# Layer 0, VectorE stream: the per-block epilogue is split into single links and interleaved with the score, transpose-remainder and edge-mask work of each step

A Trainium2 kernel in raw Bass, reviewed for correctness before it was run.

## The reference

~~~python
import numpy as np
import jax
import jax.numpy as jnp
def _softmax(x, axis=-1):
    return jax.nn.softmax(x, axis=axis)
def _gelu(x):
    return jax.nn.gelu(x, approximate=True)
def _silu(x):
    return jax.nn.silu(x)
def _sigmoid(x):
    return jax.nn.sigmoid(x)
def _layernorm(x, axis=-1, eps=1e-05):
    m = jnp.mean(x, axis=axis, keepdims=True)
    v = jnp.var(x, axis=axis, keepdims=True)
    return (x - m) / jnp.sqrt(v + eps)
def _scatter_add(tgt, idx, src, axis=0):
    return tgt.at[idx].add(src)
def _segment_sum(src, seg, n):
    return jax.ops.segment_sum(src, seg, n)
kernel_name = 'mk_adj_resnorm_d2_adj_r2_a22813'
def setup_inputs(seed: int=0):
    np.random.seed(seed)
    _w = jnp.asarray
    def _rec_inputs():
        import jax
        import jax.numpy as jnp
        _gk = jax.random.key(seed)
        x = -0.0005963 + 1.001 * jax.random.normal(jax.random.fold_in(_gk, 1), (2048, 256), jnp.float32)
        _a = jax.random.bernoulli(jax.random.fold_in(_gk, 2), 0.00390625, (2048, 2048))
        _af = _a.astype(jnp.float32)
        adj = _af
        return (x, adj)
    x, adj = _rec_inputs()
    def _L0_gnn_setup():
        import jax, jax.numpy as jnp
        import numpy as np
        N = 3072
        D_IN = 256
        D_OUT = 256
        DENSITY = 0.005
        key = jax.random.key(seed)
        ks = jax.random.split(key, 12)
        x = jax.random.normal(ks[0], (N, D_IN), dtype=jnp.float32)
        adj_a = (jax.random.uniform(ks[1], (N, N)) < DENSITY).astype(jnp.float32)
        adj_b = (jax.random.uniform(ks[2], (N, N)) < DENSITY).astype(jnp.float32)
        W_sa = jax.random.normal(ks[3], (D_IN, D_OUT), dtype=jnp.float32) * (1.414 / np.sqrt(D_IN + D_OUT))
        a_sa = jax.random.normal(ks[4], (1, 2 * D_OUT), dtype=jnp.float32) * (1.414 / np.sqrt(1 + 2 * D_OUT))
        stdv = 1.0 / np.sqrt(D_OUT)
        W_gcnb = jax.random.uniform(ks[5], (D_IN, D_OUT), minval=-stdv, maxval=stdv, dtype=jnp.float32)
        b_gcnb = jax.random.uniform(ks[6], (D_OUT,), minval=-stdv, maxval=stdv, dtype=jnp.float32)
        s = 1.0 / np.sqrt(2 * D_IN)
        Wa = jax.random.uniform(ks[7], (1, 2 * D_IN), minval=-s, maxval=s, dtype=jnp.float32)
        ba = jax.random.uniform(ks[8], (1,), minval=-s, maxval=s, dtype=jnp.float32)
        Wb = jax.random.uniform(ks[9], (1, 2 * D_IN), minval=-s, maxval=s, dtype=jnp.float32)
        bb = jax.random.uniform(ks[10], (1,), minval=-s, maxval=s, dtype=jnp.float32)
        return {'x': x, 'adj_a': adj_a, 'adj_b': adj_b, 'W_sa': W_sa, 'a_sa': a_sa, 'W_gcnb': W_gcnb, 'b_gcnb': b_gcnb, 'Wa': Wa, 'ba': ba, 'Wb': Wb, 'bb': bb}
    _L0_gnn_all = _L0_gnn_setup()
    _L0_gnn_in = {k: v for k, v in _L0_gnn_all.items() if k in ('W_sa', 'a_sa', 'W_gcnb', 'b_gcnb', 'Wa', 'ba', 'Wb', 'bb')}
    del _L0_gnn_all
    def _L1_gnn_setup():
        import jax, jax.numpy as jnp
        import numpy as np
        N = 1024
        HID = 256
        H = 8
        key = jax.random.key(seed)
        ks = jax.random.split(key, 8)
        x = jax.random.normal(ks[0], (N, HID), dtype=jnp.float32)
        sp = jax.random.normal(ks[1], (N, N), dtype=jnp.float32)
        zero_mask = jax.random.uniform(ks[2], (N, N)) < 0.2
        spatial_encoding = jnp.where(zero_mask, 0.0, sp)
        edge_encoding = jax.random.normal(ks[3], (N, N), dtype=jnp.float32)
        s = 1.0 / np.sqrt(HID)
        Wq = jax.random.normal(ks[4], (HID, HID * H), dtype=jnp.float32) * s
        Wk = jax.random.normal(ks[5], (HID, HID * H), dtype=jnp.float32) * s
        Wv = jax.random.normal(ks[6], (HID, HID * H), dtype=jnp.float32) * s
        Wout = jax.random.normal(ks[7], (HID * H, HID), dtype=jnp.float32) * (1.0 / np.sqrt(HID * H))
        return {'x': x, 'spatial_encoding': spatial_encoding, 'edge_encoding': edge_encoding, 'Wq': Wq, 'Wk': Wk, 'Wv': Wv, 'Wout': Wout}
    _L1_gnn_all = _L1_gnn_setup()
    _L1_gnn_in = {k: v for k, v in _L1_gnn_all.items() if k in ('Wq', 'Wk', 'Wv', 'Wout')}
    del _L1_gnn_all
    return {'x': x, 'adj': adj, 'L0_gnn_W_sa': _L0_gnn_in['W_sa'], 'L0_gnn_a_sa': _L0_gnn_in['a_sa'], 'L0_gnn_W_gcnb': _L0_gnn_in['W_gcnb'], 'L0_gnn_b_gcnb': _L0_gnn_in['b_gcnb'], 'L0_gnn_Wa': _L0_gnn_in['Wa'], 'L0_gnn_ba': _L0_gnn_in['ba'], 'L0_gnn_Wb': _L0_gnn_in['Wb'], 'L0_gnn_bb': _L0_gnn_in['bb'], 'L1_gnn_Wq': _L1_gnn_in['Wq'], 'L1_gnn_Wk': _L1_gnn_in['Wk'], 'L1_gnn_Wv': _L1_gnn_in['Wv'], 'L1_gnn_Wout': _L1_gnn_in['Wout']}
def reference(x, adj, L0_gnn_W_sa, L0_gnn_a_sa, L0_gnn_W_gcnb, L0_gnn_b_gcnb, L0_gnn_Wa, L0_gnn_ba, L0_gnn_Wb, L0_gnn_bb, L1_gnn_Wq, L1_gnn_Wk, L1_gnn_Wv, L1_gnn_Wout):
    import jax
    import jax.numpy as jnp
    def _L0_gnn_ref(x, adj_a, adj_b, W_sa, a_sa, W_gcnb, b_gcnb, Wa, ba, Wb, bb):
        import jax, jax.numpy as jnp
        import numpy as np
        N = 3072
        D_IN = 256
        D_OUT = 256
        DENSITY = 0.005
        type_sum_a = adj_a @ x
        type_sum_b = adj_b @ x
        attn_a = jax.nn.sigmoid(jnp.concatenate([type_sum_a, x], axis=1) @ Wa.T + ba)
        attn_b = jax.nn.sigmoid(jnp.concatenate([type_sum_b, x], axis=1) @ Wb.T + bb)
        h = x @ W_sa
        Hd = h.shape[1]
        s_left = h @ a_sa[0, :Hd]
        s_right = h @ a_sa[0, Hd:]
        scores = s_left[:, None] + s_right[None, :]
        e = jnp.where(adj_a != 0, jnp.exp(-jax.nn.leaky_relu(scores, 0.01)), 0.0)
        attn = e / (jnp.sum(e, axis=1, keepdims=True) + 1e-05)
        x_a = attn @ h
        x_b = adj_b @ (x @ W_gcnb) + b_gcnb
        return jax.nn.sigmoid(attn_a * x_a + attn_b * x_b)
    def _L1_gnn_ref(x, spatial_encoding, edge_encoding, Wq, Wk, Wv, Wout):
        import jax, jax.numpy as jnp
        import numpy as np
        N = 1024
        HID = 256
        H = 8
        n, d = x.shape
        h = Wq.shape[1] // d
        scale = d ** (-0.5)
        q = (x @ Wq).reshape(h, n, d)
        k = (x @ Wk).reshape(h, n, d)
        v = (x @ Wv).reshape(h, n, d)
        a = jnp.einsum('hnd,hmd->hnm', q, k) * scale
        a = a + spatial_encoding + edge_encoding
        mask = spatial_encoding == 0.0
        a = jnp.where(mask, -1000000.0, a)
        a = jax.nn.softmax(a, axis=-1)
        a = jnp.where(mask, 0.0, a)
        out = jnp.einsum('hnm,hmd->hnd', a, v)
        out = out.transpose(1, 0, 2).reshape(n, h * d)
        return out @ Wout
    x = _layernorm(x + _L0_gnn_ref(x, adj, adj, L0_gnn_W_sa, L0_gnn_a_sa, L0_gnn_W_gcnb, L0_gnn_b_gcnb, L0_gnn_Wa, L0_gnn_ba, L0_gnn_Wb, L0_gnn_bb), axis=-1)
    x = _layernorm(x + _L1_gnn_ref(x, adj, adj, L1_gnn_Wq, L1_gnn_Wk, L1_gnn_Wv, L1_gnn_Wout), axis=-1)
    return x
_drawn_inputs = setup_inputs
def setup_inputs(seed=0):
    import zlib
    import numpy as np
    out = dict(_drawn_inputs(seed))
    spreads = {}
    factors = {'L0_gnn_b_gcnb': 8.0}
    for name, (base, spread) in spreads.items():
        noise = np.random.default_rng([zlib.crc32(name.encode()), seed]).standard_normal(out[name].shape)
        drawn = base * np.exp(spread * noise) if base else spread * noise
        out[name] = jnp.asarray(drawn.astype(out[name].dtype))
    for name, factor in factors.items():
        out[name] = (out[name] * factor).astype(out[name].dtype)
    return out
~~~

## The kernel before

This version passed the check below.

Parts that the change does not touch are left out, as marked.

~~~python
import concourse.bass as bass
from concourse import mybir
from contextlib import ExitStack
P = 128
BANK = 512
BIG = float(2 ** 100)
REF_MASK = -1.0e6
LOWEST = -3.0e38
def gnn_two_layers(nc, x, adj, w_sa, a_sa, w_gcnb, b_gcnb, wa, ba, wb, bb, wq, wk, wv, wout, out):
    f32, f32r = mybir.dt.float32, mybir.dt.float32r
    ALU, ACT, AX = mybir.AluOpType, mybir.ActivationFunctionType, mybir.AxisListType
    N, D = x.shape
    HEADS = wq.shape[1] // D
    C = HEADS
    R = N // C
    KT = D // P
    RC = R // P
    NT = N // P
    QCH = N // BANK
    LN_EPS = 1e-5
    bias_d = nc.dram_tensor("bias_scratch", (NT, P, N), f32, kind="Internal").ap()
    x1_d = nc.dram_tensor("x1_scratch", (P, NT * D), f32, kind="Internal").ap()
    x1t_d = nc.dram_tensor("x1t_scratch", (P, KT, N), f32, kind="Internal").ap()
    whole = ExitStack()
    with whole:
        bank = [whole.enter_context(nc.psum_tensor(f"bank{i}", [P, BANK], f32)) for i in range(8)]
        def keep(name, shape, dt=f32):
            return whole.enter_context(nc.sbuf_tensor(name, shape, dt))
# ... lines 29 to 32 left out
def layer0(nc, g):
    f32, f32r, ALU, ACT = g["f32"], g["f32r"], g["ALU"], g["ACT"]
    N, D, C, RC, KT, NT, QCH = (g[k] for k in ("N", "D", "C", "RC", "KT", "NT", "QCH"))
    bank, ident, masked_count = g["bank"], g["ident"], g["masked_count"]
    GW = D + 2
    HW = D + 1
    RING = 4
    JP = NT // 2
    TURN = 2 * JP
    IB = RC * P
    ADDS = 4
    LEAST = -8872.0
    LINKS = 14
    ctx = ExitStack()
    with ctx:
        def sb(name, shape, dt=f32):
            return ctx.enter_context(nc.sbuf_tensor("l0_" + name, shape, dt))
        def sem(name):
            return ctx.enter_context(nc.semaphore("l0_" + name))
# ... lines 52 to 96 left out
        XT_SLOTS = KT * RC * 2
# ... lines 98 to 100 left out
        SLOTS = GATE0 + 1
# ... lines 102 to 107 left out
        class Turn:
            def __init__(self, kind, it):
                self.kind, self.it = kind, it
            def live(self, back):
                return {"first": back >= 0, "loop": True, "drain": back < 0}[self.kind]
            def step(self, s, lag):
                return s - lag if self.live(s - lag) else None
            def block(self, s, at):
                b, m = divmod(s - at, JP)
                return b if m == 0 and self.live(b) else None
            def n(self, per_step, k):
                return self.it * (per_step * TURN) + k
            def blocks(self, per_block, k):
                return self.it * (per_block * 2) + k
        def turns(eng, body):
# ... lines 123 to 131 left out
        def _(sp):
            xv = g["x"].rearrange("(rc p c) d -> p rc c d", rc=RC, p=P)
            for i in (0, 2):
                rc, ch = divmod(i, 2)
                sp.dma_start(xn[:, rc, 4 * ch:4 * ch + 4, :], xv[:, rc, 4 * ch:4 * ch + 4, :]).then_inc(in_x[i], 16)
            sp.dma_start(proj[:, :, 0:D], g["w_gcnb"].rearrange("(k p) n -> p k n", p=P)).then_inc(in_w, 16)
            sp.dma_start(proj[:, :, GW:GW + D], g["w_sa"].rearrange("(k p) n -> p k n", p=P)).then_inc(in_w, 16)
# ... lines 139 to 159 left out
            sp.dma_start(g["x1t_d"], xt[:]).then_inc(stored, 16)
            sp.wait_ge(x1_ready, C)
            sp.dma_start(g["x1_d"], xn[:].rearrange("p r c d -> p (r c d)")).then_inc(stored, 16)
            sp.wait_ge(stored, 32)
            for rc in range(RC):
                sp.wait_ge(bias_stored[rc], 16 * C)
        @block.gpsimd
        def _(pool):
# ... lines 168 to 171 left out
            def body(turn, steps):
                for s in range(steps):
                    if (e := turn.step(s, 2)) is not None:
                        wait(pool, et_hi_ready, turn.n(1, e + 1))
                        wait(pool, h_done, turn.n(1, e + 1 - RING))
                        nc.gpsimd.tensor_tensor(et_lo[e % RING][:], edge[e % RING][:], et_hi[e % RING][:].bitcast(f32),
                                                ALU.subtract).then_inc(et_lo_ready, 1)
                    part, rc = s % ADDS, s // ADDS % RC
                    rc = 1 - rc
                    if (c := turn.block(s, ADDS * (rc + 1) + part)) is not None:
                        wait(pool, counted, turn.blocks(RC, c * RC + rc + 1))
                        cols = slice(C // ADDS * part, C // ADDS * (part + 1))
                        src = adj_n[c % 2][:, rc, :].rearrange("p (r c) -> p c r", c=C)[:, cols, :]
                        nc.gpsimd.tensor_tensor(bias_t[rc][:, cols, :], bias_t[rc][:, cols, :], src, ALU.add).then_inc(bias_added, 1)
            turns(pool, body)
        @block.tensor
        def _(pe):
# ... lines 189 to 228 left out
            def products(s, acc, t_hi, t_lo, m_hi, m_lo, done):
                jp = s % JP
                for jj in range(2):
                    j = 2 * jp + jj
                    for rc in range(RC):
                        o, rows = bank[acc + rc][:, 0:GW], slice(rc * P, (rc + 1) * P)
                        first, end = jp == 0 and jj == 0, jp == JP - 1 and jj == 1
                        nc.tensor.matmul(o, t_hi[s % RING][:, jj, rows], m_hi[:, j, :], start=first, stop=False)
                        nc.tensor.matmul(o, t_hi[s % RING][:, jj, rows], m_lo[:, j, :], start=False, stop=False)
                        last = nc.tensor.matmul(o, t_lo[s % RING][:, jj, rows], m_hi[:, j, :], start=False, stop=end)
                last.then_inc(done, 1)
            def body(turn, steps):
                for s in range(steps):
                    if (t := turn.step(s, 0)) is not None:
                        par, jp = divmod(t, JP)
                        if jp == 0:
                            pe.wait_ge(adj_in[par], turn.it * 16 + 16)
                        wait(pe, e_masked, turn.n(1, t - 3))
                        for jj in range(2):
                            for rc in range(RC):
                                j = 2 * jp + jj
                                last = nc.tensor.transpose(bank[4 + t % 4][:, (jj * RC + rc) * P:(jj * RC + rc + 1) * P],
                                                           adj_n[par][:, rc, j * P:(j + 1) * P], ident[:])
                        last.then_inc(t_full, 1)
                    if (t := turn.step(s, 4)) is not None:
                        wait(pe, et_lo_ready, turn.n(1, t + 1))
                        if t % JP == 0:
                            wait(pe, ph_copied, turn.blocks(1, t // JP))
                        products(t, 2, et_hi, et_lo, h_hi, h_lo, h_done)
                    if (t := turn.step(s, 2)) is not None:
                        wait(pe, at_lo_ready, turn.n(1, t + 1))
                        if t % JP == 0:
                            wait(pe, pg_copied, turn.blocks(1, t // JP))
                        products(t, 0, at_hi, at_lo, g_hi, g_lo, g_done)
            turns(pe, body)
            pe.wait_ge(x1_ready, C)
            for n, (kt, rc, ch) in enumerate(xt_order()):
                for i in range(4):
                    last = nc.tensor.transpose(bank[n][:, i * P:(i + 1) * P], xn[:, rc, 4 * ch + i, kt * P:(kt + 1) * P], ident[:])
                last.then_inc(x1t_full, 1)
        @block.scalar
        def _(act):
            xv = g["x"].rearrange("(rc p c) d -> p rc c d", rc=RC, p=P)
            for i in (1, 3):
                rc, ch = divmod(i, 2)
                act.dma_start(xn[:, rc, 4 * ch:4 * ch + 4, :], xv[:, rc, 4 * ch:4 * ch + 4, :]).then_inc(in_x[i], 16)
            act.dma_start(a_bc, g["a_sa"].partition_broadcast(P)).then_inc(in_small, 16)
            for i, w in enumerate((g["wa"], g["wb"])):
                col = w.rearrange("o (s k p) -> p s k o", s=2, p=P)
                act.dma_start(proj[:, :, D + i:D + i + 1], col[:, 0], allow_slow_non_contiguous=True).then_inc(in_small, 16)
                act.dma_start(gate_x[:, :, i:i + 1], col[:, 1], allow_slow_non_contiguous=True).then_inc(in_small, 16)
            act.dma_start(b_bc[:], g["b_gcnb"].partition_broadcast(P)).then_inc(in_small, 16)
            for i, b in enumerate((g["ba"], g["bb"])):
                act.dma_start(gate_b[:, i:i + 1], b.partition_broadcast(P)).then_inc(in_small, 16)
            for s in range(PROJ0, LEFT0):
                j, which = divmod(s - PROJ0, 2)
                act.wait_ge(slot_full, s + 1)
                if which == 0:
                    nc.scalar.copy(g_hi[:, j, :], slot_bank[s][:, 0:GW]).then_inc(slot_hi, 1)
                else:
                    nc.scalar.copy(h_hi[:, j, 0:D], slot_bank[s][:, 0:D]).then_inc(slot_hi, 1)
            def body(turn, steps):
                def mixed_at(c, k):
                    return turn.blocks(LINKS, c * LINKS + k)
                for s in range(steps):
                    if (c := turn.block(s, 10)) is not None:
                        act.wait_ge(g_done, turn.n(1, (c + 1) * JP))
                        wait(act, mixed, mixed_at(c - 1, 8))
                        nc.scalar.copy(pg[:, 0, :], bank[0][:, 0:GW])
                        nc.scalar.copy(pg[:, 1, :], bank[1][:, 0:GW]).then_inc(pg_copied, 1)
                    if (c := turn.block(s, 12)) is not None:
                        act.wait_ge(h_done, turn.n(1, (c + 1) * JP))
                        nc.scalar.copy(ph[:, 0, :], bank[2][:, 0:GW])
                        nc.scalar.copy(ph[:, 1, :], bank[3][:, 0:GW]).then_inc(ph_copied, 1)
                    if (e := turn.step(s, 0)) is not None:
                        act.wait_ge(leaky_ready, turn.n(1, e + 1))
                        nc.scalar.activation(edge[e % RING][:], edge[e % RING][:], ACT.Exp, scale=-1.0).then_inc(exp_ready, 1)
                    if (t := turn.step(s, 0)) is not None:
                        act.wait_ge(t_full, turn.n(1, t + 1))
                        wait(act, g_done, turn.n(1, t + 1 - RING))
                        nc.scalar.copy(at_hi[t % RING][:], bank[4 + t % 4][:].rearrange("p (j i) -> p j i", j=2)).then_inc(at_hi_ready, 1)
                    if (e := turn.step(s, 2)) is not None:
                        act.wait_ge(e_masked, turn.n(1, e + 1))
                        wait(act, h_done, turn.n(1, e + 1 - RING))
                        nc.scalar.copy(et_hi[e % RING][:], edge[e % RING][:]).then_inc(et_hi_ready, 1)
                    for rc, at in ((0, 3), (1, 7)):
                        if (c := turn.block(s, at)) is not None:
                            act.wait_ge(mask_ready, turn.blocks(RC, c * RC + rc + 1))
                            tile = turn.it * (2 * RC) + c * RC + rc
                            nc.scalar.activation(count_junk[:], bias_t[rc][:].rearrange("p c r -> p (c r)"), ACT.Copy, scale=-1.0 / BIG,
                                                 accum_out=masked_count[:, bass.ds(tile, 1)]).then_inc(counted, 1)
                            act.wait_ge(counted, turn.blocks(RC, c * RC + rc + 1))
                    if (c := turn.block(s, 13)) is not None:
                        act.wait_ge(mixed, mixed_at(c, 1))
                        nc.scalar.activation(gates[:, 1], gates[:, 0], ACT.Tanh, scale=0.5).then_inc(gate_tanh, 1)
                    if (c := turn.block(s, 14)) is not None:
                        act.wait_ge(mixed, mixed_at(c, 8))
                        nc.scalar.activation(mix[:, 1], mix[:, 0], ACT.Tanh, scale=0.5).then_inc(mix_tanh, 1)
                    if (c := turn.block(s, 17)) is not None:
                        act.wait_ge(mixed, mixed_at(c, 13))
                        nc.scalar.activation(rstd[:, 1, :], rstd[:, 0, :], ACT.Sqrt).then_inc(std_ready, 1)
            turns(act, body)
            for n in range(0, XT_SLOTS, 2):
                act.wait_ge(x1t_full, n + 1)
                nc.scalar.copy(xt_dst(xt, *xt_order()[n]), bank[n][:].rearrange("x (c p) -> x c p", c=4)).then_inc(x1t_ready, 1)
        @block.vector
        def _(dve):
            nc.vector.memset(ones[:], 1.0)
            nc.vector.memset(h_lo[:].bitcast(f32), 0.0)
            nc.vector.memset(h_hi[:, :, D + 1:GW].bitcast(f32), 0.0)
            nc.vector.memset(h_hi[:, :, D:D + 1].bitcast(f32), 1.0)
            for s, (kt, rc, ch) in enumerate(xt_order()):
                dve.wait_ge(slot_full, s + 1)
                nc.vector.tensor_copy(xt_dst(xt, kt, rc, ch), slot_bank[s][:].rearrange("x (c p) -> x c p", c=4)).then_inc(slot_free, 1)
            dve.wait_ge(in_w, 32)
            dve.wait_ge(in_small, 128)
            for kt in range(KT):
                for o, dst in ((0, wl[:, kt, :]), (D, proj[:, kt, GW + D:GW + D + 1])):
                    nc.vector.tensor_tensor_reduce(out=junk[:], in0=proj[:, kt, GW:GW + D], in1=a_bc[:, o:o + D], scale=1.0,
                                                   scalar=0.0, op0=ALU.mult, op1=ALU.add, accum_out=dst).then_inc(wl_ready, 1)
                    dve.wait_ge(wl_ready, 2 * kt + (o > 0) + 1)
            for kt in range(KT):
                nc.vector.tensor_scalar(wl_rep[:, kt, :], ones[:], wl[:, kt, :], None, ALU.mult).then_inc(wl_done, 1)
            for s in range(PROJ0, LEFT0):
                j, which = divmod(s - PROJ0, 2)
                dve.wait_ge(slot_hi, s - PROJ0 + 1)
                if which == 0:
                    nc.vector.tensor_tensor(g_lo[:, j, :], slot_bank[s][:, 0:GW], g_hi[:, j, :].bitcast(f32), ALU.subtract).then_inc(slot_free, 1)
                else:
                    nc.vector.tensor_copy(s_right[:, j:j + 1], slot_bank[s][:, D:D + 1])
                    nc.vector.tensor_tensor(h_lo[:, j, 0:D], slot_bank[s][:, 0:D], h_hi[:, j, 0:D].bitcast(f32), ALU.subtract).then_inc(slot_free, 1)
            for q in range(QCH):
                s = LEFT0 + q
                dve.wait_ge(slot_full, s + 1)
                rc, half = divmod(q, 2)
                nc.vector.tensor_copy(s_left[:, :, rc, half * 64:half * 64 + 64],
                                      slot_bank[s][:].rearrange("x (p c) -> x c p", c=C)).then_inc(slot_free, 1)
            dve.wait_ge(slot_full, SLOTS)
            nc.vector.tensor_tensor(gate_xi[:, :, :], slot_bank[SLOTS - 1][:, 0:2 * NT].rearrange("p (t o) -> p t o", o=2),
                                    gate_b[:].rearrange("p (u o) -> p u o", u=1).broadcast_to((P, NT, 2)), ALU.add).then_inc(slot_free, 1)
            dve.wait_ge(slot_free, SLOTS)
            def body(turn, steps):
                def leaky(t):
                    par, jp = divmod(t, JP)
                    r = t % RING
                    wait(dve, et_lo_ready, turn.n(1, t + 1 - RING))
                    for jj in range(2):
                        j = 2 * jp + jj
                        row = s_left[:, bass.ds(turn.it * 2 + par, 1)].rearrange("x o r p -> x (o r p)")
                        last = nc.vector.tensor_scalar(edge[r][:, jj, :], row, s_right[:, j:j + 1], LEAST, ALU.add, ALU.max)
                    last.then_inc(z_ready, 1)
                    dve.wait_ge(z_ready, turn.n(1, t + 1))
                    nc.vector.scalar_tensor_tensor(out=edge[r][:], in0=edge[r][:], scalar=0.01, in1=edge[r][:],
                                                   op0=ALU.mult, op1=ALU.max).then_inc(leaky_ready, 1)
                def transposed(t):
                    r, tr = t % RING, bank[4 + t % 4][:].rearrange("p (j i) -> p j i", j=2)
                    dve.wait_ge(at_hi_ready, turn.n(1, t + 1))
                    nc.vector.tensor_tensor(at_lo[r][:], tr, at_hi[r][:].bitcast(f32), ALU.subtract).then_inc(at_lo_ready, 1)
                    dve.wait_ge(exp_ready, turn.n(1, t + 1))
                    nc.vector.scalar_tensor_tensor(out=edge[r][:], in0=tr, scalar=0.0, in1=edge[r][:],
                                                   op0=ALU.not_equal, op1=ALU.mult).then_inc(e_masked, 1)
                def mask(c, rc):
                    dve.wait_ge(adj_in[c % 2], turn.it * 16 + 16)
                    wait(dve, bias_stored[rc], turn.blocks(16, 16 * c))
                    src = adj_n[c % 2][:, rc, :].rearrange("p (r c) -> p c r", c=C)
                    nc.vector.tensor_scalar(bias_t[rc][:], src, 0.0, -BIG, ALU.is_equal, ALU.mult).then_inc(mask_ready, 1)
                def epilogue(c, part):
                    made = {0: 0, 1: 4, 2: 8, 3: 10, 4: 13}[part]
                    t0 = turn.it * 4 + c * 2
                    def link(ins):
                        nonlocal made
                        made += 1
                        ins.then_inc(mixed, 1)
                        dve.wait_ge(mixed, turn.blocks(LINKS, c * LINKS + made))
                    if part == 0:
                        dve.wait_ge(pg_copied, turn.blocks(1, c + 1))
                        dve.wait_ge(ph_copied, turn.blocks(1, c + 1))
                        link(nc.vector.tensor_tensor(gates[:, 0], pg[:, :, D:D + 2], gate_xi[:, bass.ds(t0, 2), :], ALU.add))
                        link(nc.vector.tensor_tensor(mix[:, 0], pg[:, :, 0:D], b_bc[:].rearrange("p (u d) -> p u d", u=1).broadcast_to((P, RC, D)), ALU.add))
                        link(nc.vector.tensor_scalar(den[:, 0, :].rearrange("p (r o) -> p r o", o=1), ph[:, :, D:D + 1], 1e-5, None, ALU.add))
                        link(nc.vector.reciprocal(den[:, 1, :], den[:, 0, :]))
                    if part == 1:
                        dve.wait_ge(gate_tanh, turn.blocks(1, c + 1))
                        link(nc.vector.tensor_scalar(gates[:, 2], gates[:, 1], 0.5, 0.5, ALU.mult, ALU.add))
                        link(nc.vector.tensor_tensor(gates[:, 0, :, 0:1], gates[:, 2, :, 0:1], den[:, 1, :].rearrange("p (r o) -> p r o", o=1), ALU.mult))
                        for rc in range(RC):
                            last = nc.vector.tensor_scalar(ph[:, rc, 0:D], ph[:, rc, 0:D], gates[:, 0, rc, 0:1], None, ALU.mult)
                        link(last)
                        for rc in range(RC):
                            last = nc.vector.scalar_tensor_tensor(out=mix[:, 0, rc, :], in0=mix[:, 0, rc, :], scalar=gates[:, 2, rc, 1:2],
                                                                  in1=ph[:, rc, 0:D], op0=ALU.mult, op1=ALU.add)
                        link(last)
                    if part == 2:
                        dve.wait_ge(mix_tanh, turn.blocks(1, c + 1))
                        link(nc.vector.tensor_scalar(mix[:, 1], mix[:, 1], 0.5, 0.5, ALU.mult, ALU.add))
                        xc = xn[:, :, bass.ds(turn.it * 2 + c, 1), :].rearrange("p r o d -> p r (o d)")
                        link(nc.vector.tensor_tensor(mix[:, 0], mix[:, 1], xc, ALU.add))
                    if part == 3:
                        for rc in range(RC):
                            last = nc.vector.bn_stats(stats[:, rc, :], mix[:, 0, rc, :])
                        link(last)
                        dve.sem_inc(dve_tick)
                        for rc in range(RC):
                            last = nc.vector.bn_aggr(moments[:, rc, :], stats[:, rc, :])
                        link(last)
                        link(nc.vector.tensor_scalar(rstd[:, 0, :].rearrange("p (r o) -> p r o", o=1), moments[:, :, 1:2], g["LN_EPS"], None, ALU.add))
                    if part == 4:
                        dve.wait_ge(std_ready, turn.blocks(1, c + 1))
                        link(nc.vector.reciprocal(rstd[:, 2, :], rstd[:, 1, :]))
                        for rc in range(RC):
                            row = xn[:, rc, bass.ds(turn.it * 2 + c, 1), :].rearrange("p o d -> p (o d)")
                            last = nc.vector.tensor_scalar(row, mix[:, 0, rc, :], moments[:, rc, 0:1], rstd[:, 2, rc:rc + 1],
                                                           ALU.subtract, ALU.mult)
                        last.then_inc(x1_ready, 1)
                        assert made == LINKS
                for s in range(steps):
                    if (t := turn.step(s, 0)) is not None:
                        leaky(t)
                    if (t := turn.step(s, 1)) is not None:
                        transposed(t)
                    for rc, at in ((0, 2), (1, 6)):
                        if (c := turn.block(s, at)) is not None:
                            mask(c, rc)
                    for part, at in enumerate((12, 13, 15, 16, 18)):
                        if (c := turn.block(s, at)) is not None:
                            epilogue(c, part)
            turns(dve, body)
            for n in range(1, XT_SLOTS, 2):
                dve.wait_ge(x1t_full, n + 1)
                nc.vector.tensor_copy(xt_dst(xt, *xt_order()[n]), bank[n][:].rearrange("x (c p) -> x c p", c=4)).then_inc(x1t_ready, 1)
def layer1(nc, g):
    f32, f32r, ALU, ACT, AX = g["f32"], g["f32r"], g["ALU"], g["ACT"], g["AX"]
    N, D, HEADS, C, R, RC, KT, NT = (g[k] for k in ("N", "D", "HEADS", "C", "R", "RC", "KT", "NT"))
    bank, ident, masked_count = g["bank"], g["ident"], g["masked_count"]
    NB = N // BANK
    TPB = BANK // P
    QCH = N // BANK
    CH = D * C // BANK
    PROBS = TPB + 1
    RING = 3
    HALF_SCALE = D ** -0.5 / 2
    PROJ = 2 * CH
    SLOTS_H = 3 * PROJ + NT * QCH + NB * TPB // 2
    SPLITS_H = 3 * CH
    ctx = ExitStack()
    with ctx:
        def sb(name, shape, dt=f32):
            return ctx.enter_context(nc.sbuf_tensor("l1_" + name, shape, dt))
        def sem(name):
            return ctx.enter_context(nc.semaphore("l1_" + name))
        kt_hi, kt_lo = sb("kt_hi", [P, KT, N], f32r), sb("kt_lo", [P, KT, N], f32r)
        v_hi, v_lo = sb("v_hi", [P, NT, D], f32r), sb("v_lo", [P, NT, D], f32r)
        qt_hi, qt_lo = sb("qt_hi", [P, KT, BANK], f32r), sb("qt_lo", [P, KT, BANK], f32r)
        probs = sb("probs", [P, PROBS, N])
        pt_hi, pt_lo = ([sb(f"pt_{w}{i}", [P, BANK], f32r) for i in range(RING)] for w in ("hi", "lo"))
        ot_hi, ot_lo = sb("ot_hi", [P, KT, BANK], f32r), sb("ot_lo", [P, KT, BANK], f32r)
        w_raw = [sb(f"w_raw{i}", [P, KT, BANK]) for i in range(2)]
        w_hi, w_lo = ([sb(f"w_{w}{i}", [P, KT, BANK], f32r) for i in range(2)] for w in ("hi", "lo"))
        xh_raw, xh_hi, xh_lo = sb("xh_raw", [P, KT, R]), sb("xh_hi", [P, KT, R], f32r), sb("xh_lo", [P, KT, R], f32r)
        wo_raw, wo_hi, wo_lo = sb("wo_raw", [P, KT, D]), sb("wo_hi", [P, KT, D], f32r), sb("wo_lo", [P, KT, D], f32r)
        bias_t = [sb(f"bias_t{i}", [P, N]) for i in range(2)]
        y = sb("y", [P, NT, D])
        maxes = sb("maxes", [P, NT, QCH + 1])
        row_max = sb("row_max", [P, NT, 1])
        exp_bias = sb("exp_bias", [P, NT])
        den = sb("den", [P, NT])
        capped, masked_exp, masked_sum, rden = (sb(n, [P, NT]) for n in ("capped", "masked_exp", "masked_sum", "rden"))
        ref_mask = sb("ref_mask", [P, 1])
        stats = sb("stats", [P, NT, 6])
        mv = sb("mv", [P, NT, 2])
        rstd = sb("rstd", [P, 3, NT])
        pool_tick, dve_tick = sem("pool_tick"), sem("dve_tick")
        ready, w_in, x_in, wo_in = sem("ready"), [sem("w_in0"), sem("w_in1")], sem("xh_in"), sem("wo_in")
        bias_in = [sem("bias_in0"), sem("bias_in1")]
# ... lines 503 to 511 left out
        class Walk:
            PER_HEAD = dict(slot=SLOTS_H, proj=3 * PROJ, split=SPLITS_H, used=SPLITS_H, rows=1, head=1, tile=NT, block=NB, pt=NB * NT)
# ... lines 514 to 517 left out
            def at(self, what, k=0):
                here = self.n[what] + k
                return here if self.it is None else self.it * self.PER_HEAD[what] + here
            def past(self, what, k=1):
                self.n[what] += k
        def walk_heads(w, eng, start, rest, end):
# ... lines 524 to 529 left out
            for k, per in w.PER_HEAD.items():
                made = w.n[k] - before[k]
                assert made in (0, per), (k, made, per)
                w.n[k] += (HEADS - 2) * made
            w.out_slot += (HEADS - 2) * SLOTS_H
            end()
        def order(do, first):
# ... lines 537 to 540 left out
            for j in range(CH):
                do.project("k", j)
                do.split()
            if not first:
                do.lead(NB - 1)
            do.project("q", 0)
            do.split()
            if not first:
                do.attend(NB - 1)
                do.project_out(NB - 1)
# ... lines 551 to 575 left out
        WEIGHTS = ["k"] * CH + ["q"] * 2 + ["v"] * CH + ["q"] * 2
        CHUNK = list(range(CH)) + [0, 1] + list(range(CH)) + [2, 3]
# ... lines 578 to 580 left out
        def _(pool):
            def load_w(i, h):
# ... lines 583 to 586 left out
                else:
                    pool.wait_ge(w_split, h * SPLITS_H + i - 1)
                    pool.sem_inc(pool_tick)
                pool.dma_start(w_raw[i % 2][:], v[:, :, CHUNK[i] * BANK:(CHUNK[i] + 1) * BANK]).then_inc(w_in[i % 2], 16)
            pool.dma_start(xh_raw[:], g["x1t_d"][:, :, 0:R]).then_inc(x_in, 16)
# ... lines 592 to 596 left out
            with pool.Fori(1, HEADS) as h:
                pool.wait_ge(xh_split, h)
                pool.sem_inc(pool_tick)
                pool.dma_start(xh_raw[:], g["x1t_d"][:, :, bass.ds(h * R, R)]).then_inc(x_in, 16)
                load_w(0, h)
                load_w(1, h)
                pool.wait_ge(wo_split, h)
                pool.sem_inc(pool_tick)
                pool.dma_start(wo_raw[:], g["wout"][bass.ds(h * D, D), :].rearrange("(k p) n -> p k n", p=P)).then_inc(wo_in, 16)
                for i in range(2, SPLITS_H):
                    load_w(i, h)
# ... lines 608 to 632 left out
        def _(pe):
# ... lines 634 to 644 left out
            class Do:
# ... lines 646 to 649 left out
                def out_weights(self):
                    self.wo_lag = 0
                def project(self, which, j):
                    if which == "k" and j == 0:
                        w.past("head")
# ... lines 655 to 726 left out
        def _(act):
            w = Walk()
            class Do:
# ... lines 730 to 744 left out
                def out_weights(self):
# ... lines 746 to 749 left out
                    nc.scalar.copy(wo_hi[:], wo_raw[:]).then_inc(wo_hi_ready, 1)
                def project(self, which, j):
                    for i in range(2):
                        b = bank[w.n["slot"] % 4]
# ... lines 754 to 779 left out
                def exponentials(self, nb, t, tile):
                    n = nb * TPB + t
                    p = probs[:, n % PROBS, :]
                    act.wait_ge(scores_ready, tile)
                    nc.scalar.activation(p, p, ACT.Exp, bias=exp_bias[:, n:n + 1], scale=2.0, accum_out=den[:, n:n + 1]).then_inc(probs_ready, 1)
                def transposed(self, nb, k):
                    w.past("pt")
                    act.wait_ge(pt_full, w.at("pt"))
                    if w.it is not None or w.n["pt"] > RING:
                        act.wait_ge(pt_used, w.at("pt", -RING))
                    nc.scalar.copy(pt_hi[(nb * NT + k) % RING][:], bank[4 + k % 2][:]).then_inc(pt_hi_ready, 1)
                def lead(self, nb):
                    w.past("block")
                    self.transposed(nb, 0)
                    self.transposed(nb, 1)
                def attend(self, nb):
# ... lines 796 to 803 left out
                    for d in range(KT):
                        nc.scalar.copy(ot_hi[:, d, :], bank[6 + d][:]).then_inc(ot_hi_ready, 1)
                    cols = slice(nb * TPB, (nb + 1) * TPB)
                    act.wait_ge(capped_ready, w.at("block"))
# ... lines 808 to 815 left out
            act.wait_ge(y_step, 2)
            nc.scalar.activation(rstd[:, 1, :], rstd[:, 0, :], ACT.Sqrt).then_inc(std_ready, 1)
        @block.vector
        def _(dve):
            w = Walk()
            class Do:
# ... lines 822 to 832 left out
                def out_weights(self):
# ... lines 834 to 836 left out
                    if w.it is None:
                        nc.vector.memset(y[:], 0.0)
                def project(self, which, j):
                    for i in range(2):
                        b = bank[w.n["slot"] % 4]
# ... lines 842 to 850 left out
                        else:
                            def part(t):
                                return t[:, 4 * j:4 * j + 4, :].rearrange("p (c r) d -> p r c d", r=RC)[:, i]
                            last = self.lo(part(v_lo), b[:].rearrange("p (c d) -> p c d", c=2), part(v_hi))
                        last.then_inc(slot_free, 1)
                def scores(self, nb, t):
# ... lines 857 to 861 left out
                    for q in range(QCH):
# ... lines 863 to 869 left out
                        nc.vector.tensor_tensor_reduce(out=probs[:, n % PROBS, keys], in0=b[:], in1=bias_t[n % 2][:, keys], scale=1.0, scalar=LOWEST,
                                                       op0=ALU.add, op1=ALU.max, accum_out=maxes[:, n, q:q + 1]).then_inc(slot_free, 1)
                    dve.wait_ge(slot_free, w.at("slot"))
                    nc.vector.tensor_reduce(out=row_max[:, n, :], in_=maxes[:, n, :], axis=AX.X, op=ALU.max).then_inc(max_ready, 1)
                    dve.wait_ge(max_ready, w.at("tile"))
                    nc.vector.tensor_scalar(exp_bias[:, n:n + 1], row_max[:, n, :], -2.0, None, ALU.mult).then_inc(scores_ready, 1)
                    if t == TPB - 1:
                        cols = slice(nb * TPB, (nb + 1) * TPB)
# ... lines 878 to 882 left out
                def transposed(self, nb, k):
                    w.past("pt")
                    r = (nb * NT + k) % RING
                    dve.wait_ge(pt_hi_ready, w.at("pt"))
                    self.lo(pt_lo[r][:], bank[4 + k % 2][:], pt_hi[r][:]).then_inc(pt_split, 1)
                def lead(self, nb):
                    w.past("block")
                    self.transposed(nb, 0)
                    self.transposed(nb, 1)
                def attend(self, nb):
# ... lines 893 to 899 left out
                    dve.wait_ge(masked_ready, w.at("block"))
                    nc.vector.tensor_tensor(masked_sum[:, cols], masked_exp[:, cols], masked_count[:, cols], ALU.mult).then_inc(den_step, 1)
                    dve.wait_ge(den_step, w.at("block") * 3 - 2)
                    nc.vector.tensor_tensor(masked_sum[:, cols], masked_sum[:, cols], den[:, cols], ALU.add).then_inc(den_step, 1)
                    dve.wait_ge(den_step, w.at("block") * 3 - 1)
                    nc.vector.reciprocal(rden[:, cols], masked_sum[:, cols]).then_inc(den_step, 1)
                def project_out(self, nb):
                    dve.wait_ge(den_step, w.at("block") * 3)
# ... lines 908 to 919 left out
            floor = maxes[:, :, QCH:QCH + 1]
            nc.vector.tensor_scalar(row_max[:], masked_count[:].rearrange("p (t o) -> p t o", o=1), 0.0, -LOWEST, ALU.is_equal, ALU.mult).then_inc(floor_step, 1)
            dve.wait_ge(floor_step, 1)
            nc.vector.tensor_scalar(floor, row_max[:], -1.0, REF_MASK / 2, ALU.mult, ALU.add).then_inc(ready, 1)
            dve.wait_ge(ready, 1)
            walk_heads(w, dve, lambda: order(do, True), lambda: order(do, False), lambda: last_part(do))
# ... lines 926 to 940 left out
            dve.wait_ge(summed, 3)
            nc.vector.tensor_scalar(rstd[:, 0, :].rearrange("p (t o) -> p t o", o=1), mv[:, :, 1:2], g["LN_EPS"], None, ALU.add).then_inc(y_step, 1)
            dve.wait_ge(std_ready, 1)
            nc.vector.reciprocal(rstd[:, 2, :], rstd[:, 1, :]).then_inc(summed, 1)
            dve.wait_ge(summed, 4)
            for t in range(NT):
                nc.vector.tensor_scalar(y[:, t, :], y[:, t, :], mv[:, t, 0:1], rstd[:, 2, t:t + 1], ALU.subtract,
                                        ALU.mult).then_inc(normed, 1)
_INS = ["x", "adj", "L0_gnn_W_sa", "L0_gnn_a_sa", "L0_gnn_W_gcnb", "L0_gnn_b_gcnb", "L0_gnn_Wa", "L0_gnn_ba",
        "L0_gnn_Wb", "L0_gnn_bb", "L1_gnn_Wq", "L1_gnn_Wk", "L1_gnn_Wv", "L1_gnn_Wout"]
def kernel(**inputs):
# ... lines 952 to 957 left out
    for name in _INS:
        a = _np.ascontiguousarray(inputs[name])
        arrays[f"in_{name}_dram"] = a
        args.append(nc.dram_tensor(f"in_{name}_dram", a.shape, _mybir.dt.from_np(a.dtype), kind="ExternalInput").ap())
    args.append(nc.dram_tensor("out_0_dram", (2048, 256), _mybir.dt.float32, kind="ExternalOutput").ap())
# ... lines 963 to 966 left out
~~~

## The change

The old epilogue ran chains of small dependent VectorE instructions back to back, and each waited at once for the one before it. The new version issues the fourteen links one by one at chosen places in a step, between `score`, `adjacency_lo`, `leaky` and `edge_mask`, so that a link's wait on its predecessor is covered by independent work. `leaky` and `transposed` are each cut into two halves for the same reason. The arithmetic, the `mixed` count of 14 per block and the steps at which other engines join in stay as they were.

~~~diff
--- before.py
+++ after.py
@@ -367,92 +367,126 @@
             nc.vector.tensor_tensor(gate_xi[:, :, :], slot_bank[SLOTS - 1][:, 0:2 * NT].rearrange("p (t o) -> p t o", o=2),
                                     gate_b[:].rearrange("p (u o) -> p u o", u=1).broadcast_to((P, NT, 2)), ALU.add).then_inc(slot_free, 1)
             dve.wait_ge(slot_free, SLOTS)
             def body(turn, steps):
-                def leaky(t):
+                def score(t):
                     par, jp = divmod(t, JP)
-                    r = t % RING
                     wait(dve, et_lo_ready, turn.n(1, t + 1 - RING))
                     for jj in range(2):
                         j = 2 * jp + jj
                         row = s_left[:, bass.ds(turn.it * 2 + par, 1)].rearrange("x o r p -> x (o r p)")
-                        last = nc.vector.tensor_scalar(edge[r][:, jj, :], row, s_right[:, j:j + 1], LEAST, ALU.add, ALU.max)
+                        last = nc.vector.tensor_scalar(edge[t % RING][:, jj, :], row, s_right[:, j:j + 1], LEAST, ALU.add, ALU.max)
                     last.then_inc(z_ready, 1)
+                def leaky(t):
                     dve.wait_ge(z_ready, turn.n(1, t + 1))
-                    nc.vector.scalar_tensor_tensor(out=edge[r][:], in0=edge[r][:], scalar=0.01, in1=edge[r][:],
+                    nc.vector.scalar_tensor_tensor(out=edge[t % RING][:], in0=edge[t % RING][:], scalar=0.01, in1=edge[t % RING][:],
                                                    op0=ALU.mult, op1=ALU.max).then_inc(leaky_ready, 1)
                 def transposed(t):
-                    r, tr = t % RING, bank[4 + t % 4][:].rearrange("p (j i) -> p j i", j=2)
+                    return bank[4 + t % 4][:].rearrange("p (j i) -> p j i", j=2)
+                def adjacency_lo(t):
                     dve.wait_ge(at_hi_ready, turn.n(1, t + 1))
-                    nc.vector.tensor_tensor(at_lo[r][:], tr, at_hi[r][:].bitcast(f32), ALU.subtract).then_inc(at_lo_ready, 1)
+                    nc.vector.tensor_tensor(at_lo[t % RING][:], transposed(t), at_hi[t % RING][:].bitcast(f32),
+                                            ALU.subtract).then_inc(at_lo_ready, 1)
+                def edge_mask(t):
                     dve.wait_ge(exp_ready, turn.n(1, t + 1))
-                    nc.vector.scalar_tensor_tensor(out=edge[r][:], in0=tr, scalar=0.0, in1=edge[r][:],
+                    nc.vector.scalar_tensor_tensor(out=edge[t % RING][:], in0=transposed(t), scalar=0.0, in1=edge[t % RING][:],
                                                    op0=ALU.not_equal, op1=ALU.mult).then_inc(e_masked, 1)
                 def mask(c, rc):
                     dve.wait_ge(adj_in[c % 2], turn.it * 16 + 16)
                     wait(dve, bias_stored[rc], turn.blocks(16, 16 * c))
                     src = adj_n[c % 2][:, rc, :].rearrange("p (r c) -> p c r", c=C)
                     nc.vector.tensor_scalar(bias_t[rc][:], src, 0.0, -BIG, ALU.is_equal, ALU.mult).then_inc(mask_ready, 1)
-                def epilogue(c, part):
-                    made = {0: 0, 1: 4, 2: 8, 3: 10, 4: 13}[part]
+                def epilogue(c, link):
                     t0 = turn.it * 4 + c * 2
-                    def link(ins):
-                        nonlocal made
-                        made += 1
-                        ins.then_inc(mixed, 1)
-                        dve.wait_ge(mixed, turn.blocks(LINKS, c * LINKS + made))
-                    if part == 0:
+                    def made(k):
+                        dve.wait_ge(mixed, turn.blocks(LINKS, c * LINKS + k))
+                    if link == 0:
                         dve.wait_ge(pg_copied, turn.blocks(1, c + 1))
+                        last = nc.vector.tensor_tensor(gates[:, 0], pg[:, :, D:D + 2], gate_xi[:, bass.ds(t0, 2), :], ALU.add)
+                    if link == 1:
+                        last = nc.vector.tensor_tensor(mix[:, 0], pg[:, :, 0:D], b_bc[:].rearrange("p (u d) -> p u d", u=1).broadcast_to((P, RC, D)), ALU.add)
+                    if link == 2:
                         dve.wait_ge(ph_copied, turn.blocks(1, c + 1))
-                        link(nc.vector.tensor_tensor(gates[:, 0], pg[:, :, D:D + 2], gate_xi[:, bass.ds(t0, 2), :], ALU.add))
-                        link(nc.vector.tensor_tensor(mix[:, 0], pg[:, :, 0:D], b_bc[:].rearrange("p (u d) -> p u d", u=1).broadcast_to((P, RC, D)), ALU.add))
-                        link(nc.vector.tensor_scalar(den[:, 0, :].rearrange("p (r o) -> p r o", o=1), ph[:, :, D:D + 1], 1e-5, None, ALU.add))
-                        link(nc.vector.reciprocal(den[:, 1, :], den[:, 0, :]))
-                    if part == 1:
+                        last = nc.vector.tensor_scalar(den[:, 0, :].rearrange("p (r o) -> p r o", o=1), ph[:, :, D:D + 1], 1e-5, None, ALU.add)
+                    if link == 3:
+                        made(3)
+                        last = nc.vector.reciprocal(den[:, 1, :], den[:, 0, :])
+                    if link == 4:
                         dve.wait_ge(gate_tanh, turn.blocks(1, c + 1))
-                        link(nc.vector.tensor_scalar(gates[:, 2], gates[:, 1], 0.5, 0.5, ALU.mult, ALU.add))
-                        link(nc.vector.tensor_tensor(gates[:, 0, :, 0:1], gates[:, 2, :, 0:1], den[:, 1, :].rearrange("p (r o) -> p r o", o=1), ALU.mult))
+                        last = nc.vector.tensor_scalar(gates[:, 2], gates[:, 1], 0.5, 0.5, ALU.mult, ALU.add)
+                    if link == 5:
+                        made(5)
+                        last = nc.vector.tensor_tensor(gates[:, 0, :, 0:1], gates[:, 2, :, 0:1], den[:, 1, :].rearrange("p (r o) -> p r o", o=1), ALU.mult)
+                    if link == 6:
+                        made(6)
                         for rc in range(RC):
                             last = nc.vector.tensor_scalar(ph[:, rc, 0:D], ph[:, rc, 0:D], gates[:, 0, rc, 0:1], None, ALU.mult)
-                        link(last)
+                    if link == 7:
+                        made(7)
                         for rc in range(RC):
                             last = nc.vector.scalar_tensor_tensor(out=mix[:, 0, rc, :], in0=mix[:, 0, rc, :], scalar=gates[:, 2, rc, 1:2],
                                                                   in1=ph[:, rc, 0:D], op0=ALU.mult, op1=ALU.add)
-                        link(last)
-                    if part == 2:
+                    if link == 8:
                         dve.wait_ge(mix_tanh, turn.blocks(1, c + 1))
-                        link(nc.vector.tensor_scalar(mix[:, 1], mix[:, 1], 0.5, 0.5, ALU.mult, ALU.add))
+                        last = nc.vector.tensor_scalar(mix[:, 1], mix[:, 1], 0.5, 0.5, ALU.mult, ALU.add)
+                    if link == 9:
+                        made(9)
                         xc = xn[:, :, bass.ds(turn.it * 2 + c, 1), :].rearrange("p r o d -> p r (o d)")
-                        link(nc.vector.tensor_tensor(mix[:, 0], mix[:, 1], xc, ALU.add))
-                    if part == 3:
+                        last = nc.vector.tensor_tensor(mix[:, 0], mix[:, 1], xc, ALU.add)
+                    if link == 10:
+                        made(10)
+                        dve.sem_inc(dve_tick)
                         for rc in range(RC):
                             last = nc.vector.bn_stats(stats[:, rc, :], mix[:, 0, rc, :])
-                        link(last)
+                    if link == 11:
+                        made(11)
                         dve.sem_inc(dve_tick)
                         for rc in range(RC):
                             last = nc.vector.bn_aggr(moments[:, rc, :], stats[:, rc, :])
-                        link(last)
-                        link(nc.vector.tensor_scalar(rstd[:, 0, :].rearrange("p (r o) -> p r o", o=1), moments[:, :, 1:2], g["LN_EPS"], None, ALU.add))
-                    if part == 4:
+                    if link == 12:
+                        made(12)
+                        last = nc.vector.tensor_scalar(rstd[:, 0, :].rearrange("p (r o) -> p r o", o=1), moments[:, :, 1:2], g["LN_EPS"], None, ALU.add)
+                    if link == 13:
                         dve.wait_ge(std_ready, turn.blocks(1, c + 1))
-                        link(nc.vector.reciprocal(rstd[:, 2, :], rstd[:, 1, :]))
-                        for rc in range(RC):
-                            row = xn[:, rc, bass.ds(turn.it * 2 + c, 1), :].rearrange("p o d -> p (o d)")
-                            last = nc.vector.tensor_scalar(row, mix[:, 0, rc, :], moments[:, rc, 0:1], rstd[:, 2, rc:rc + 1],
-                                                           ALU.subtract, ALU.mult)
-                        last.then_inc(x1_ready, 1)
-                        assert made == LINKS
+                        last = nc.vector.reciprocal(rstd[:, 2, :], rstd[:, 1, :])
+                    last.then_inc(mixed, 1)
+                def normalize(c):
+                    dve.wait_ge(mixed, turn.blocks(LINKS, (c + 1) * LINKS))
+                    for rc in range(RC):
+                        row = xn[:, rc, bass.ds(turn.it * 2 + c, 1), :].rearrange("p o d -> p (o d)")
+                        last = nc.vector.tensor_scalar(row, mix[:, 0, rc, :], moments[:, rc, 0:1], rstd[:, 2, rc:rc + 1],
+                                                       ALU.subtract, ALU.mult)
+                    last.then_inc(x1_ready, 1)
+                def links(s, at, *which):
+                    if (c := turn.block(s, at)) is not None:
+                        for link in which:
+                            epilogue(c, link)
                 for s in range(steps):
                     if (t := turn.step(s, 0)) is not None:
+                        score(t)
+                    links(s, 13, 3)
+                    links(s, 14, 5)
+                    links(s, 16, 10)
+                    links(s, 18, 13)
+                    if (t := turn.step(s, 1)) is not None:
+                        adjacency_lo(t)
+                    links(s, 14, 6)
+                    links(s, 16, 11)
+                    if (t := turn.step(s, 0)) is not None:
                         leaky(t)
+                    links(s, 15, 8)
+                    if (c := turn.block(s, 18)) is not None:
+                        normalize(c)
                     if (t := turn.step(s, 1)) is not None:
-                        transposed(t)
+                        edge_mask(t)
+                    links(s, 12, 0, 1, 2)
+                    links(s, 13, 4)
+                    links(s, 14, 7)
+                    links(s, 15, 9)
+                    links(s, 16, 12)
                     for rc, at in ((0, 2), (1, 6)):
                         if (c := turn.block(s, at)) is not None:
                             mask(c, rc)
-                    for part, at in enumerate((12, 13, 15, 16, 18)):
-                        if (c := turn.block(s, at)) is not None:
-                            epilogue(c, part)
             turns(dve, body)
             for n in range(1, XT_SLOTS, 2):
                 dve.wait_ge(x1t_full, n + 1)
                 nc.vector.tensor_copy(xt_dst(xt, *xt_order()[n]), bank[n][:].rearrange("x (c p) -> x c p", c=4)).then_inc(x1t_ready, 1)
~~~

## The check

The check is the build for the chip, then a run in the instruction-level simulator with its race detector on. The run must end, and the outputs must be finite and agree with the reference within bounds. The ways it can end:

A. it passes
B. a data race: two accesses to the same memory (SBUF, PSUM or DRAM) that nothing orders, a PSUM bank conflict among them
C. a semaphore race: a wait that different increments can meet, or an increment or clear that is not ordered with a wait and can change what the wait sees
D. deadlock or hang: instructions wait on each other for ever, whether the build finds the cycle, the simulator stops, or the run times out
E. NaN or inf turns up in an output or on the way
F. wrong values: finite, but they differ from the reference by more than the check allows
G. a read of memory that was never written or still holds another tile's data, or an access out of bounds
H. the build refuses the kernel: no space, an operand or instruction that the hardware rules do not allow, or a check of the builder such as low-precision accumulation
I. the chip stops the program with an error

## The review, before the run

Sizes: NT = 16, JP = 8, TURN = 16, RC = 2, C = 8, RING = 4, LINKS = 14.

**Same-engine read after write (highest risk).** The Trainium skill's page "VectorE: DVE Perf Modes" says program order alone does not make this safe, so each pair needs a wait. The old `link` waited after every increment; the new code waits only before a consumer.
- Links 0, 1 and 2 are independent of one another: `gates[:, 0]`, `mix[:, 0]`, `den[:, 0]`.
- Link 3 reads `den[:, 0]` after `made(3)`.
- Link 5 reads `gates[:, 2]` and `den[:, 1]` after `made(5)`. Link 6 reads `gates[:, 0]` after `made(6)`.
- Link 7 reads `ph`, `mix[:, 0]` and `gates[:, 2]` after `made(7)`.
- Links 9, 10, 11 and 12 wait for 9, 10, 11 and 12. `normalize` waits for `(c + 1) * LINKS`.
- Links 4, 8 and 13 read ScalarE results behind `gate_tanh`, `mix_tanh` and `std_ready`.
- `leaky` still waits `z_ready` at t+1, with no other `score` in between.

**Order and count of `mixed`.** For one block, step 12 issues 0, 1, 2; step 13 issues 3 then 4; step 14 issues 5, 6, 7; step 15 issues 8, 9; step 16 issues 10, 11, 12; step 18 issues 13 and then `normalize`. Modulo 8 these steps are 4, 5, 6, 7, 0 and 2, so two blocks never share a step. The next block's link 0 comes at step 20. Every self-wait equals the exact number of earlier increments. ScalarE's 1, 8 and 13 still mean links 0, 0–7 and 0–12. Only VectorE increments `mixed`. Back-to-back increments by one engine already occur in `wl_done`.

**Turn edges.** `block(s, 16)` gives b = -2 at s = 0 and -1 at s = 8; with `it` = 1, b = -2 counts from 28 - 28 = 0. The drain reaches `at` = 18 at s = 10, as before. `adjacency_lo(-1)` and `edge_mask(-1)` use ring slot 3 and bank 7, as before.

**Cross-engine reuse.**
- `pg`: links 0 and 1 read it; ScalarE's next copy waits `mixed_at(c - 1, 8)`.
- `ph`: link 7 is the last reader, at step 14. ScalarE passes `mixed_at(c, 8)` before its next `ph` copy at step 20. `ph_copied` now guards link 2, the first reader of `ph`.
- `gates[:, 0]` is overwritten by link 5 after link 4 waited `gate_tanh`. `mix[:, 0]` is overwritten by link 9 after link 8 waited `mix_tanh`.
- `rstd[:, 0]` is rewritten only after the previous `std_ready` wait.
- `moments` and `mix` are read by `normalize` at step 18; their next writes come at steps 24 and 20, on the same engine.

**PSUM.** `adjacency_lo(t)` and `edge_mask(t)` read bank `4 + t % 4` after `at_hi_ready`. TensorE rewrites that bank at t+4 behind `e_masked` at t+1. Since `adjacency_lo(t)` precedes `edge_mask(t)`, the increment covers both reads.

**Deadlock.** The least trusted place is link 13, whose `std_ready` wait moved to the front of step 18, ahead of `adjacency_lo(17)`, `leaky(18)` and `edge_mask(17)`. ScalarE's Sqrt is at step 17 and needs `leaky(17)`, `t_full` for 17, `e_masked` for 15 and link 12 from step 16; all precede it. TensorE's transpose 17 needs `e_masked` 14, also done.
- Link 4 needs ScalarE step 13, hence `leaky(13)`, which is issued earlier in that step.
- Link 8 at step 15 needs the step 14 tanh, which needs link 7 at the end of step 14.
- `adjacency_lo(s-1)` now precedes `leaky(s)`, but `at_hi(s-1)` needs only `leaky(s-1)`.
- `mask` now follows the epilogue; no epilogue wait depends on the same step's mask.

**Edges, bias and builder.** `score` keeps `et_lo_ready` before reusing `edge`; `mask` keeps `adj_in` and `bias_stored`. `bn_stats` now follows a wait directly and gets the same `dve.sem_inc(dve_tick)` as `bn_aggr`; nothing waits on `dve_tick`. Operands, shapes and numerics are unchanged, and the loop holds fewer register-valued waits.

Chances: A 0.88, B 0.04, C 0.02, D 0.02, E 0.005, F 0.015, G 0.005, H 0.01, I 0.005.

Forecast: A

## The result

The version failed with a data race.

~~~text
RaceCondition: Single-core race (core 0)
WRITE(l0_mix) without proper synchronization with prior op READ(l0_mix) which is DVE instruction #550, but this WRITE is only synchronized with DVE instructions through #549.
Prior Instruction I-2840 : DVE TensorScalarPtr wait:S[l0_mixed]>=98 out=[dt.float32@l0_xn_set+1536:[[4096, 128], [1, 256]]] in=[dt.float32@l0_mix_set:[[1024, 128], [1, 256]], dt.float32@l0_moments_set:[[4, 128], [1, 1]], dt.float32@l0_rstd_set+4:[[6, 128], [1, 1]]] op0=AluOpType.subtract reverse0=False op1=AluOpType.mult reverse1=False apply_transpose=False is_tensor_scalar_addr=False is_scalar_tensor_tensor=False is_tensor_tensor_scan=False negate_second_output=False 
Current Instruction I-2844 : DVE TensorTensor out=[dt.float32@l0_mix_set:[[1024, 128], [1, 512]]] in=[dt.float32@l0_pg_set:[[516, 128], [258, 2], [1, 256]], dt.float32@l0_b_bc_set:[[256, 128], [0, 2], [1, 256]]] op=AluOpType.add  update:S[l0_mixed]++1
~~~

## The repair

A later version passed the same check. Against the failing version:

~~~diff
--- before.py
+++ after.py
@@ -397,18 +397,19 @@
                     nc.vector.tensor_scalar(bias_t[rc][:], src, 0.0, -BIG, ALU.is_equal, ALU.mult).then_inc(mask_ready, 1)
                 def epilogue(c, link):
                     t0 = turn.it * 4 + c * 2
                     def made(k):
                         dve.wait_ge(mixed, turn.blocks(LINKS, c * LINKS + k))
                     if link == 0:
                         dve.wait_ge(pg_copied, turn.blocks(1, c + 1))
                         last = nc.vector.tensor_tensor(gates[:, 0], pg[:, :, D:D + 2], gate_xi[:, bass.ds(t0, 2), :], ALU.add)
                     if link == 1:
+                        wait(dve, x1_ready, turn.blocks(1, c))
                         last = nc.vector.tensor_tensor(mix[:, 0], pg[:, :, 0:D], b_bc[:].rearrange("p (u d) -> p u d", u=1).broadcast_to((P, RC, D)), ALU.add)
                     if link == 2:
                         dve.wait_ge(ph_copied, turn.blocks(1, c + 1))
                         last = nc.vector.tensor_scalar(den[:, 0, :].rearrange("p (r o) -> p r o", o=1), ph[:, :, D:D + 1], 1e-5, None, ALU.add)
                     if link == 3:
                         made(3)
                         last = nc.vector.reciprocal(den[:, 1, :], den[:, 0, :])
                     if link == 4:
                         dve.wait_ge(gate_tanh, turn.blocks(1, c + 1))
~~~

## Why

The conflict is between `normalize` of one block and link 1 of the next block. Both are on VectorE. `normalize` reads `mix[:, 0, rc, :]`, and link 1 overwrites `mix[:, 0]` with `pg` plus `b_bc`. This is a write after a read.

**Which trip.** The prior instruction waits for `l0_mixed` >= 98, and 98 = 7 * 14. Its output starts at `l0_xn_set+1536`, and 1536 = 6 * 256. It is therefore `normalize` of the seventh block (block 6) with `rc` = 0, since `rc` = 1 would add 2048. The writer is link 1 of block 7.

There are C = 8 blocks of JP = 8 steps, so four turns of 16 steps. Block 6 starts at step 48 and is normalized at step 66. Block 7 starts at step 56 and reaches link 1 at step 68. With four turns before it, the drain starts at step 64, so these are drain steps s = 2 and s = 4. The body of `turns` is left out, but `it` = 4 and c = -2 give exactly 98 and xn row 6.

**Why nothing orders the two there.** In a full turn, step 19 lies between them. `score(19)` increments `z_ready` after `normalize` in program order, and `leaky(19)` waits for it. That wait orders link 1 behind `normalize` by accident.

In the drain, `live` accepts only `back < 0`, so `score` and `leaky` are off and `adjacency_lo` and `edge_mask` run only at s = 0. After `normalize` at s = 2, no link is due for the rest of that step or at s = 3. At s = 4, links 0 and 1 are due. The VectorE instructions between the reported read and the write are `normalize` for `rc` = 1 and link 0.

Link 0 waits for `pg_copied`. ScalarE's copy itself waits for `g_done`, whose last VectorE input is `adjacency_lo` at s = 0, and for `mixed_at(c - 1, 8)`; both rest on VectorE work older than `normalize`. Link 1 has no wait of its own.

The last VectorE completion known before link 1 is therefore the one `normalize` waited for: link 13 of block 6, the VectorE instruction just before it. That fits "only synchronized with DVE instructions through #549" against a read at #550.

**Why the old version passed.** Its `link` helper waited on `mixed` straight after every increment. Link 0's increment came after `normalize` on the same queue, so the wait after link 0 put link 1 behind `normalize` even in the drain. The change kept VectorE's waits on `mixed` only in front of true consumers. Links 0 and 1 share no data, so that wait was dropped.

**The repair.** The one added line is `wait(dve, x1_ready, turn.blocks(1, c))` in link 1. `normalize` increments `x1_ready` once per block on its last instruction. For c = -1 and `it` = 4 the wait asks for 4 * 2 - 1 = 7, which is the increment made by block 6.

This is a cure and not a silencing, because the write now waits for the completion of the instructions that read the buffer. It cannot hang, because `normalize` of the previous block stands earlier in VectorE's own order. In full turns it merely repeats an ordering that `z_ready` already gives.

The rest of the reordering stayed and passed; the split of `leaky` and `transposed`, the moved `std_ready` wait and the extra `sem_inc` change nothing between `normalize` and link 1 in the drain, and have nothing to do with the fault.

One report is printed. By the code, the read for `rc` = 1 is exposed in the same way.

## On a chip

Nothing shown establishes harm on a chip. The Trainium skill's page "VectorE: DVE Perf Modes" measures stale data only for a read after a write between consecutive VectorE instructions, and says one intervening instruction removes it; here the hazard is a write after a read, with `normalize` for `rc` = 1 and link 0 in between for the reported pair, and link 0 alone for the `rc` = 1 read. Harm looks unlikely, but a write after a read is not measured there and no chip run is shown.

## The review in hindsight

The review missed it and gave B 0.04. The step that went wrong is this sentence: "`moments` and `mix` are read by `normalize` at step 18; their next writes come at steps 24 and 20, on the same engine." It found the exact pair and closed it with "on the same engine", though its first section had said that program order alone is not enough for a read after a write. That section asked only about reads after writes and never applied the same test to overwrites.

A second gap is "Links 0, 1 and 2 are independent of one another". This is true as data flow. But the deleted wait after link 0 had also held link 1 behind everything older on VectorE, and the review did not ask what else the removed waits had ordered.

The code could have shown it. For the pair at steps 18 and 20, the question was which VectorE wait between them names an increment made after `normalize`. In a full turn one answer is `leaky`'s `z_ready`. With `live` in its "drain" form, `score` and `leaky` vanish, and blocks 6 and 7 have nothing. The review named the drain once, to confirm that `at` = 18 is reached at s = 10, and did not ask which waits are off there.

## What to carry to other kernels

When a change removes waits that followed every instruction, list what each wait also ordered by being late in the queue, overwrites of buffers still being read included. "Same engine" does not close such a pair of VectorE instructions under this check; name the increment and the wait, or an explicit drain, between the two. Repeat the search in the first and draining trips, where the instructions whose waits gave the ordering may be switched off.
